# A change to a kernel

A Trainium2 kernel in raw Bass. Each change is traced through the code before it is run; then its result is given, and at the end why.

## The inputs

From the reference program:

~~~python
kernel_name = 'mk_metaformer_d2_conv_nhwc768_r4_f30307'
~~~

The reference program's inputs, by name, type and shape:

~~~text
x: float32 [4, 32, 32, 192]
L0_conv_qkv_w: float32 [576, 192]
L0_conv_qkv_b: float32 [576]
L0_conv_proj_w: float32 [192, 192]
L0_conv_proj_b: float32 [192]
L0_conv_rel_pos_h: float32 [63, 16]
L0_conv_rel_pos_w: float32 [63, 16]
L0_ffn_gate_w: float32 [8, 192]
L0_ffn_gate_bank: float32 [8, 192, 384]
L0_ffn_up_bank: float32 [8, 192, 384]
L0_ffn_down_bank: float32 [8, 384, 192]
L1_conv_qkv_w: float32 [576, 192]
L1_conv_qkv_b: float32 [576]
L1_conv_proj_w: float32 [192, 192]
L1_conv_proj_b: float32 [192]
L1_conv_rel_pos_h: float32 [63, 16]
L1_conv_rel_pos_w: float32 [63, 16]
L1_ffn_ln1_g: float32 [192]
L1_ffn_ln1_b: float32 [192]
L1_ffn_in_w: float32 [576, 192]
L1_ffn_in_b: float32 [576]
L1_ffn_out_w: float32 [192, 192]
L1_ffn_out_b: float32 [192]
L1_ffn_mlp_w1: float32 [192, 768]
L1_ffn_mlp_b1: float32 [768]
L1_ffn_mlp_w2: float32 [768, 192]
L1_ffn_mlp_b2: float32 [192]
L1_ffn_ln2_g: float32 [192]
L1_ffn_ln2_b: float32 [192]
L1_ffn_gate_w: float32 [4, 192]
L1_ffn_gate_b: float32 [4]
L1_ffn_exp_w1: float32 [4, 192, 768]
L1_ffn_exp_b1: float32 [4, 768]
L1_ffn_exp_w2: float32 [4, 768, 192]
L1_ffn_exp_b2: float32 [4, 192]
~~~

## The kernel

This version passes the check below. Parts that the changes do not touch are left out, as marked.

~~~python
from contextlib import ExitStack
import numpy as np
import concourse.bass as bass
from concourse import mybir
F32 = mybir.dt.float32
F16 = mybir.dt.float16
U32 = mybir.dt.uint32
ALU = mybir.AluOpType
ACT = mybir.ActivationFunctionType
AX = mybir.AxisListType
B, SIDE, C, NH, HD = 4, 32, 192, 12, 16
L = SIDE * SIDE
T = B * L
P = 128
TILES = T // P
CHUNK = 512
C0, C1 = P, C - P
GROUPS = 3
GH = NH // GROUPS
GW = GH * HD
KT = L // P
QSIDE = SIDE // 2
Q = QSIDE * QSIDE
PAIRS = B * NH // 2
RING = 3
HALF, HALVES = C // 2, 2 * B
R_REL = 0
R_QK = 64
R_MAX = 96
R_LOW = 97
R_END = R_LOW + HD
# ... lines 32 to 34 left out
class Pool:
# ... lines 36 to 39 left out
    def __exit__(self, *what):
        if what[0] is None:
# ... lines 42 to 63 left out
def layer_norm(nc, name, src, eps, stats, turned_to, ident, gain=None, shift=None, parts=None, inner=None, direct=False):
    with Pool(nc, name) as m:
# ... lines 66 to 74 left out
        with nc.Block() as block:
            @block.vector
            def _(dve):
# ... lines 78 to 95 left out
                if inner is not None:
# ... lines 97 to 109 left out
                if direct:
                    xa_hi, xa_lo, xb = parts
                    def low(n):
                        u, cols = n % 2, slice(n * CHUNK, (n + 1) * CHUNK)
# ... lines 114 to 138 left out
                if parts is not None:
# ... lines 140 to 150 left out
            def _(act):
                for turn in range(1 if inner is None else 2):
                    act.wait_ge(s_chain, MOMENTS * turn + VAR)
                    act.activation(std[:, :], var[:, :], ACT.Sqrt).then_inc(s_std, 1)
                if direct:
                    for n in range(TILES // 4):
                        act.wait_ge(s_turned, n + 3)
                        u, cols = n % 2, slice(n * CHUNK, (n + 1) * CHUNK)
# ... lines 159 to 161 left out
                with act.Fori(0, TILES // 8) as it:
                    for u in range(2):
                        act.wait_ge(s_turned, it * 2 + (u + 3))
                        cols = ts(it * 2 + u, CHUNK)
                        for k, (tile, n) in enumerate(((t0[u], C0), (t1[u], C1))):
                            scale = 1.0 if gain is None else gain[0:n, k:k + 1]
                            bias = 0.0 if shift is None else shift[0:n, k:k + 1]
                            act.activation(turned_to[k][0:n, cols], tile[0:n, :], ACT.Identity,
                                           bias=bias, scale=scale).then_inc(s_f32, 1)
                            if parts is not None:
# ... lines 172 to 174 left out
                        if parts is not None:
# ... lines 176 to 201 left out
def qkv(nc, name, parts, vt, w, scratch, spare=None):
    rel = "rel_h" in w
# ... lines 204 to 207 left out
    with Pool(nc, name) as m:
# ... lines 209 to 221 left out
        s_qk, s_qt, s_hi, s_lo, s_st = m.sem("qk"), m.sem("qt"), m.sem("hi"), m.sem("lo"), m.sem("st")
        s_v, s_vt = m.sem("v"), m.sem("vt")
        s_rel, s_rhi, s_rlo = m.sem("rel"), m.sem("rhi"), m.sem("rlo")
        s_byx = [m.sem(f"byx{k}") for k in range(2)]
        s_rst = [[m.sem(f"rst{k}{u}") for u in range(2)] for k in range(2)]
        if rel:
# ... lines 228 to 234 left out
        vt4 = vt[:, :].rearrange("p (a k f) -> p a k f", a=PAIRS, k=KT)
# ... lines 236 to 240 left out
        def at(c, g):
            return slice(g * T + c * CHUNK, g * T + (c + 1) * CHUNK)
        def store_rel(queue, g, k, b, half, part, bufs):
            rows = scratch["rel"][k, b * NH + g * GH:b * NH + (g + 1) * GH, half, part]
            queue.dma_start(rows.rearrange("h r n -> r h n"),
                            bufs[k][g % 2][C1 * half:C1 * (half + 1), b * L:(b + 1) * L]
                            ).then_inc(s_rst[k][g % 2], 16)
        with nc.Block() as block:
            @block.sync
            def _(sp):
                sp.dma_start(raw_a[:, 0:2 * C], w["wqk"][0:C0, :]).then_inc(s_w, 16)
                sp.dma_start(raw_a[:, 2 * C:W], w["wv"][0:C0, :]).then_inc(s_w, 16)
                for half in range(2):
                    rows = slice(C1 * half, C1 * (half + 1))
                    sp.dma_start(raw_b[rows, 0:2 * C], w["wqk"][C0:C, :]).then_inc(s_w, 16)
                    sp.dma_start(raw_b[rows, 2 * C:W], w["wv"][C0:C, :]).then_inc(s_w, 16)
                sp.dma_start(bqk[:, :], w["bqk"]).then_inc(s_b, 16)
                sp.dma_start(bv[:, :], w["bv"].broadcast_to([P, C])).then_inc(s_b, 16)
                if rel:
                    for k, key in enumerate(("rel_h", "rel_w")):
                        for h in range(GH):
                            sp.dma_start(raw[k][h * HD:(h + 1) * HD, :], w[key]).then_inc(s_tab, 16)
                    sp.dma_start(own[:, :], w["own"]).then_inc(s_tab, 16)
                for b in range(B):
                    for g in range(GROUPS):
                        sp.wait_ge(s_lo, (2 * b + 1) * GROUPS + g + 1)
                        row = (b * GROUPS + g) * GH
                        for s, at_row in ((0, 0), (1, GW)):
                            for part, buf in enumerate((high, low)):
                                sp.dma_start(scratch["qk"][s, row:row + GH, part, :, :],
                                             buf[at_row:at_row + GW, g * T + b * L:g * T + (b + 1) * L]
                                             ).then_inc(s_st, 16)
                if rel:
# ... lines 274 to 280 left out
                if rel:
# ... lines 282 to 285 left out
            def _(pool):
                pool.memset(bl[C1:P, :], 0.0).then_inc(s_zero, 1)
                pool.wait_ge(s_zero, 1)
                pool.memset(scale[0:GW, :], float(HD) ** -0.5).then_inc(s_init, 1)
                pool.memset(scale[GW:P, :], 1.0).then_inc(s_init, 1)
                pool.wait_ge(s_init, 2)
                if not rel:
# ... lines 293 to 302 left out
            def _(pe):
                pe.wait_ge(s_wl, 2)
                pe.wait_ge(s_zero, 1)
                def turned(c, g):
                    cols, wide, n = slice(c * CHUNK, (c + 1) * CHUNK), slice(g * P, (g + 1) * P), c * GROUPS + g
# ... lines 308 to 315 left out
                def values(t):
                    if t >= 4:
                        pe.wait_ge(s_vt, t - 3)
                    bank, tokens = vp[t % 4][:, 0:C], slice(t * P, (t + 1) * P)
# ... lines 320 to 329 left out
                if not rel:
# ... lines 331 to 336 left out
                for g in range(GROUPS):
                    top, rest = high[:, g * T:(g + 1) * T], low[:, g * T:(g + 1) * T]
                    for k in range(2):
                        if k:
                            for part in s_byx:
                                pe.wait_ge(part, (CHUNKS - 1) * GROUPS + g + 1)
                        for qq in range(8):
# ... lines 344 to 346 left out
                            for j in range(4):
                                r = 4 * qq + j
                                reach = slice((SIDE - 1 - r) * GH, (2 * SIDE - 1 - r) * GH)
# ... lines 350 to 361 left out
            def _(dve):
# ... lines 363 to 377 left out
                for c in range(CHUNKS):
                    for j in range(4):
                        t = 4 * c + j
                        dve.wait_ge(s_v, t + 1)
                        b, kt = t // KT, t % KT
                        dve.scalar_tensor_tensor(out=vt4[:, NH // 2 * b:NH // 2 * (b + 1), kt, :],
                                                 in0=vp[t % 4][:, 0:C].rearrange("p (g f) -> p g f", f=2 * HD),
                                                 scalar=1.0 / W_SCALE,
                                                 in1=bv[:, :].rearrange("p (g f) -> p g f", f=2 * HD),
# ... lines 387 to 392 left out
                    if rel and c:
                        turn_low(c - 1)
                    if rel and c == 0:
# ... lines 396 to 401 left out
                    if rel and c == 1:
# ... lines 403 to 406 left out
                if rel:
# ... lines 408 to 415 left out
            def _(act):
# ... lines 417 to 420 left out
                for c in range(CHUNKS):
# ... lines 422 to 430 left out
                    if rel and c == 0:
# ... lines 432 to 434 left out
                        act.activation(th[1][GW:P, :], tab[1][:, :], ACT.Identity).then_inc(s_wh, 1)
                if not rel:
                    return
                for g in range(GROUPS):
                    for k in range(2):
                        old_g, old_k = (g, 0) if k else (g - 1, 1)
                        if old_g >= 0:
                            act.wait_ge(s_rhi, old_g * 16 + 8 * old_k + 8)
                        if g == 2:
                            act.wait_ge(s_rst[k][0], 256)
                        for qq in range(8):
                            n = g * 16 + 8 * k + qq
                            act.wait_ge(s_rel, n + 1)
                            src, out, _ = rel_views(rp[qq % 4], rhi[k][g % 2], rhi[k][g % 2], k, qq)
                            act.activation(out, src, ACT.Identity).then_inc(s_rhi, 1)
                            if old_g >= 0:
                                store_rel(act, old_g, old_k, qq // 2, qq % 2, 0, rhi)
                act.wait_ge(s_rhi, GROUPS * 16)
                for qq in range(8):
                    store_rel(act, GROUPS - 1, 1, qq // 2, qq % 2, 0, rhi)
def row_of(q, r):
    return q.rearrange("p (b u s y x) -> p u y b s x", b=B, u=2, s=2, y=QSIDE)[:, r // QSIDE, r % QSIDE]
def column_of(q, r):
    return q.rearrange("p (n s x y) -> p s x n y", s=2, x=QSIDE, y=QSIDE)[:, r // QSIDE, r % QSIDE]
def row_bank(bank, k, j):
    if k == 0:
        return bank[:, :].rearrange("p (b s j x) -> p j b s x", b=B, s=2, j=4)[:, j]
    return bank[:, j * P:(j + 1) * P].rearrange("p (n y) -> p n y", y=QSIDE)
def rel_views(bank, part, high, k, qq):
    half, first = qq // 4, qq % 4 * 4
    if k == 0:
        src = bank[:, :].rearrange("p (b s m) -> p b s m", b=B, s=2)
        where = [t[:, :].rearrange("p (b u s m) -> p u b s m", b=B, u=2, s=2)[
            :, half, :, :, first * QSIDE:(first + 4) * QSIDE] for t in (part, high)]
    else:
        src = bank[:, :].rearrange("p (j n y) -> p n y j", j=4, y=QSIDE)
        where = [t[:, :].rearrange("p (n s y x) -> p s n y x", s=2, y=QSIDE, x=QSIDE)[
            :, half, :, :, first:first + 4] for t in (part, high)]
    return src, where[0], where[1]
def attention(nc, name, vt, rel, scratch, hot, ident16, by_pool, res, wo, bo, stats=None, room=None, spots=None, spare=None,
# ... lines 475 to 484 stand in the diff
        osb = [m.sb(f"o{u}", CHUNK) for u in range(RING)]
        pr = [[m.sb(f"p{h}{k}", L) for k in range(2)] for h in range(2)]
        mx = m.sb("mx", 2 * KT * 2)
        m32, m16 = m.sb("m32", 2 * KT), m.sb("m16", 2 * KT, F16)
        mrow = [m.sb(f"mrow{u}", P, F16, parts=2 * KT) for u in range(RING)]
        z, rz = m.sb("z", 64, parts=HALF), m.sb("rz", 64, parts=HALF)
        num, inv = ([spare[0:HALF, k * L:(k + 1) * L] for k in range(2)] if spare is not None else
                    [m.sb(f"t{k}", L, parts=HALF)[:, :] for k in range(2)])
        xh, xl = ctx or [m.sb(f"x{k}", HALVES * L, F16, parts=HALF)[:, :] for k in range(2)]
        pw = m.sb("pw", 2 * C, parts=HALF)
        pwh, pwl = (m.sb(n, 2 * C, F16, parts=HALF) for n in ("pwh", "pwl"))
        bias = m.sb("bias", C)
        s_rz = m.sem("rz")
        by_sync = {k: m.sem(f"{k}sync") for k in ("z", "rzst", "numinv")}
        past = by_pool["past"]
        by_pool["past"] += HALVES - 1
        s_mul, s_xh, s_x = m.sem("mul"), m.sem("xh"), m.sem("x")
        s_mul7, s_xh7, s_x7 = ([m.sem(f"{n}{c}") for c in range(2)] for n in ("mullast", "xhlast", "xlast"))
        s_pw, s_pwh, s_pwl, s_bias = m.sem("pw"), m.sem("pwh"), m.sem("pwl"), m.sem("bias")
        s_y, s_add, s_bn = m.sem("y"), m.sem("add"), m.sem("bn")
        heads = scratch["o"].rearrange("a (h c r) n -> (a h) c r n", h=2, c=2)
        zheads = scratch["rz"].rearrange("(h c) n -> h (c n)", c=2)
        sps = [m.ps(f"s{h}", L) for h in range(2)]
        mps = [m.ps(f"m{k}") for k in range(3)]
        ops = m.ps("o")
        s_ones = m.sem("ones")
        s_ld = [m.sem(f"ld{u}") for u in range(RING)]
        s_lm = [m.sem(f"lm{u}") for u in range(RING)]
        s_vs, s_mm, s_mx = m.sem("vs"), m.sem("maxprod"), m.sem("maxima")
        s_chain = m.sem("chain")
        s_m16, s_row, s_qm = m.sem("m16"), m.sem("maxrow"), m.sem("qamax")
# ... lines 516 to 539 stand in the diff
                to = qa[u][:, h * versions * L:(h + 1) * versions * L]
                for part, row in ((0, R_QK), (0, R_QK + HD), (1, R_LOW)):
                    src = scratch["qk"][0, head, part, :, :].rearrange("a r n -> (a r) n").unsqueeze(1)
                    sp.dma_start(to[row:row + HD, :].rearrange("p (v n) -> p v n", v=versions),
                                 src.broadcast_to([HD, versions, L])).then_inc(s_ld[u], 16)
                for k in range(2):
                    for half in range(2):
                        row = R_REL + 2 * QSIDE * k
                        src = scratch["rel"][k, head, half].rearrange("a p r n -> (a p r) n").unsqueeze(1)
                        dst = to[row:row + 2 * QSIDE, :].rearrange("p (u s n) -> p u s n", u=2, s=2)
                        dst = dst[:, half, :, :] if k == 0 else dst[:, :, half, :]
                        sp.dma_start(dst, src.broadcast_to([2 * QSIDE, 2, L])).then_inc(s_ld[u], 16)
        def load_maxima(sp, pair, u):
            for h in range(2):
                head = bass.ds(pair * 2 + h, 1)
                base = 64 * h
                sp.dma_start(km[u][base:base + HD, :],
                             scratch["qk"][1, head, 0, :, :].rearrange("a r n -> (a r) n")).then_inc(s_lm[u], 16)
                src = scratch["qk"][0, head, 0, :, :].rearrange("a r n -> (a r) n").unsqueeze(1)
                sp.dma_start(qm[u][base:base + HD, :].rearrange("p (v n) -> p v n", v=halves),
                             src.broadcast_to([HD, halves, L])).then_inc(s_lm[u], 16)
                if not rel:
                    continue
                src = scratch["rel"][0, head, :, 0].rearrange("a v r n -> (a r) v n")
                sp.dma_start(qm[u][base + HD:base + 2 * HD, :].rearrange("p (v n) -> p v n", v=halves),
                             src).then_inc(s_lm[u], 16)
                for half in range(2):
                    row = base + (2 + half) * HD
                    src = scratch["rel"][1, head, half, 0].rearrange("a r n -> (a r) n").unsqueeze(1)
                    sp.dma_start(qm[u][row:row + QSIDE, :].rearrange("p (v n) -> p v n", v=halves),
# ... lines 570 to 575 stand in the diff
                                 mrow[u][h * KT:(h + 1) * KT, :]).then_inc(s_at[v > 0], 16)
        EARLY = 22
        ROWS = 3
        items, PLAN = [(1, n) for n in range(EARLY, MAXES)] + [(2, n) for n in range(EARLY)], []
        for step in range(1, KT + 1):
            PLAN.append([[items.pop(0) for _ in range(2)] for _ in range(2)])
            if step == ROWS + 1:
                PLAN[-1][0].insert(0, (1, "row"))
        assert not items
        USES = [item for steps in PLAN for step in steps for item in step]
        START = [(0, n) for n in range(MAXES)] + [(1, 0), (1, 1), (0, "row")] + [(1, n) for n in range(2, EARLY)]
        def free(item, pair):
            if item[1] == "row":
                return s_qm, pair + (item[0] + 1)
            return s_mx, (pair + item[0]) * MAXES + (item[1] + 1)
        def use_bank(pe, pair, pos, item, u, skip=()):
            started = pair is None
            g = pos if started else len(START) + len(USES) * u + pos
            if item[1] == "row":
                banks = (pos,)
            else:
                banks = (pos, pos + 1) if item[1] % 2 == 0 else ()
            for before in (b - 3 for b in banks):
                if started:
                    if before >= 0:
                        pe.wait_ge(*free(START[before], 0))
                else:
                    while before >= 0 and USES[before][0] in skip:
                        before -= 3
                    pe.wait_ge(*free(USES[before], pair if before >= 0 else pair - 1))
            bank, q = mps[g % 3], 0 if started else pair
            v = (u + item[0]) % RING
            if item[1] == "row":
                pe.wait_ge(s_m16, q + (item[0] + 1))
                ins = pe.matmul(bank[0:2 * KT, 0:P], m16[:, :], ident16, start=True, stop=True)
                ins.then_inc(s_row, 1)
            else:
                n = item[1]
                h, qi, c = n % 2, n // 4, n // 2 % 2
                rows = slice(64 * h, 64 * h + RANK)
                q0 = (c if rel else 0) * L + qi * P
                ins = pe.matmul(bank[:, :], qm[v][rows, q0:q0 + P], km[v][rows, c * CHUNK:(c + 1) * CHUNK],
                                start=True, stop=True)
# ... lines 619 to 634 stand in the diff
            if kt == 0:
                pe.wait_ge(s_vs, pair * 2 + 2)
                pe.wait_ge(s_o, pair + 1)
            for h in range(2):
                for c in range(2):
                    row = 32 * (2 * h + c)
                    ins = pe.matmul(ops[row:row + 32, :], vs[u][:, (h * KT + kt) * 32:(h * KT + kt + 1) * 32],
                                    pr[h][kt % 2][:, c * CHUNK:(c + 1) * CHUNK], start=kt == 0, stop=kt == KT - 1)
            ins.then_inc(s_pv, 1)
        def pe_pair(pe, turn, pair, u, skip=()):
            pos = 0
            def maxima(steps):
                nonlocal pos
                for item in steps:
                    if item[0] not in skip:
                        if item == (2, 0):
                            pe.wait_ge(s_lm[(u + 2) % RING], (turn + (u + 2) // RING + 1) * (16 * MAX_LOADS) + CONST)
                        use_bank(pe, pair, pos, item, u, skip)
                    pos += 1
            for step in range(1, KT + 1):
                if step < KT:
                    for h in range(2):
                        score(pe, pair, u, h, step)
                elif 1 not in skip:
                    pe.wait_ge(s_ld[(u + 1) % RING], (turn + (u + 1) // RING + 1) * (16 * LOADS) + CONST)
                    for h in range(2):
                        score(pe, pair + 1, (u + 1) % RING, h, 0)
                maxima(PLAN[step - 1][0])
                weigh(pe, pair, u, step - 1)
                maxima(PLAN[step - 1][1])
        def bank_of(u, item):
            return mps[(len(START) + len(USES) * u + USES.index(item)) % 3]
        def dve_max(dve, pair, n, bank):
            dve.wait_ge(s_mm, pair * MAXES + (n + 1))
            dve.tensor_reduce(mx[:, n:n + 1], bank[:, :], AX.X, ALU.max).then_inc(s_mx, 1)
            if n < MAXES - 1:
                return
            dve.wait_ge(s_mx, pair * MAXES + MAXES)
            dve.tensor_reduce(m32[:, :].rearrange("p (h q) -> p h q", h=2),
                              mx[:, :].rearrange("p (q c h) -> p h q c", c=2, h=2),
# ... lines 675 to 677 left out
        def act_row(act, pair, u, bank):
            act.wait_ge(s_row, pair + 1)
            act.activation(mrow[u][:, :], bank[0:2 * KT, 0:P], ACT.Copy).then_inc(s_qm, 1)
        def dve_pair(dve, pair, u, skip=()):
            for item in USES:
                if item[0] not in skip and item[1] != "row":
                    dve_max(dve, pair + item[0], item[1], bank_of(u, item))
        def stage_values(pool, pair, u):
            src = vt[:, ts(pair, KT * 2 * HD)].rearrange("p (k f) -> p k f", k=KT)
            for h in range(2):
                dst = vs[u][:, h * KT * 32:(h + 1) * KT * 32].rearrange("p (k f) -> p k f", k=KT)
                pool.tensor_copy(dst[:, :, 0:HD], src[:, :, h * HD:(h + 1) * HD]).then_inc(s_vs, 1)
        def sums_of(i):
            return row_sums(scratch)[bass.ds(i * (4 * RING), 4 * RING), :].rearrange("r (q n) -> r q n", n=64)
        def load_sums(queue, i, s):
            queue.dma_start(z[:, :], sums_of(i)).then_inc(s["z"], 16)
            for c in range(2):
                queue.dma_start(num[:, c * CHUNK:(c + 1) * CHUNK], heads[bass.ds(i * (2 * RING), 2 * RING), c, 0:HD, :]
                                ).then_inc(s["numinv"], 16)
        def load_inverses(queue, i, done, s, stored):
            queue.wait_ge(s_rz, done)
            queue.dma_start(scratch["rz"][bass.ds(i * (4 * RING), 4 * RING), :].rearrange("r (q n) -> r q n", n=64),
                            rz[:, :]).then_inc(s["rzst"], 16)
            queue.wait_ge(s["rzst"], stored * 16)
            queue.dma_start(inv, zheads[bass.ds(i * (2 * RING), 2 * RING), :].unsqueeze(1).broadcast_to(
                [2 * RING, HD, L])).then_inc(s["numinv"], 16)
# ... lines 704 to 706 left out
        def project(pe):
            pe.wait_ge(s_pwl, 1)
            pe.wait_ge(s_e, PAIRS * 16)
            for i in range(TILES // 2):
                b = i // (KT // 2)
                if i % (KT // 2) == 0 and b < B - 1:
                    pe.wait_ge(s_x, 2 * b + 2)
                elif b == B - 1 and i % 2 == 0:
                    pe.wait_ge(s_x, HALVES - 1)
                    pe.wait_ge(s_x7[i % (KT // 2) // 2], 1)
                if i >= 4:
                    pe.wait_ge(s_add, i - 3)
                bank = yp[i % 4]
                for t in range(2 * i, 2 * i + 2):
                    out = bank[:, t % 2 * C:(t % 2 + 1) * C]
                    for j in range(2):
                        at = slice((2 * b + j) * L + t % KT * P, (2 * b + j) * L + (t % KT + 1) * P)
                        w = slice(j * C, (j + 1) * C)
                        pe.matmul(out, xh[:, at], pwh[:, w], start=j == 0, stop=False)
                        pe.matmul(out, xh[:, at], pwl[:, w], start=False, stop=False)
                        ins = pe.matmul(out, xl[:, at], pwh[:, w], start=False, stop=j == 1)
                ins.then_inc(s_y, 1)
        def add(dve, i):
            dve.wait_ge(s_y, i + 1)
            if i % 2 == 0:
                dve.wait_ge(s_bias, i // 2 + 1)
            cols = slice(2 * i * C, 2 * (i + 1) * C)
            dve.scalar_tensor_tensor(out=res[:, cols], in0=yp[i % 4][:, 0:2 * C], scalar=1.0 / W_SCALE,
                                     in1=res[:, cols], op0=ALU.mult, op1=ALU.add).then_inc(s_add, 1)
            if i:
                moments(dve, i - 1)
        def moments(dve, i):
            if stats is None:
                return
            dve.wait_ge(s_add, i + 1)
            for t in range(2 * i, 2 * i + 2):
                dve.bn_stats(stats[:, ts(t, 6)], res[:, ts(t, C)]).then_inc(s_bn, 1)
        def scale_last(engine, c):
            cols = slice(c * CHUNK, (c + 1) * CHUNK)
            engine.wait_ge(by_sync["numinv"], 48)
            engine.tensor_tensor(num[:, cols], num[:, cols], inv[:, cols], ALU.mult).then_inc(s_mul7[c], 1)
        def low_last(engine, c):
            cols, at = slice(c * CHUNK, (c + 1) * CHUNK), slice((HALVES - 1) * L + c * CHUNK,
                                                                (HALVES - 1) * L + (c + 1) * CHUNK)
            engine.wait_ge(s_xh7[c], 1)
            engine.tensor_tensor(xl[:, at], num[:, cols], xh[:, at], ALU.subtract).then_inc(s_x7[c], 1)
        yp = [sps[k // 2][:, k % 2 * CHUNK:(k % 2 + 1) * CHUNK] for k in range(4)]
        LAST = PAIRS // RING - 1
        LATE = [()] * (RING - 2) + [(2,), (1, 2)]
        with nc.Block() as block:
            @block.sync
            def _(sp):
# ... lines 759 to 764 stand in the diff
                        sp.dma_start(ka[u][R_REL:R_QK, h * L:(h + 1) * L], hot).then_inc(s_ld[u], 16)
                    load(sp, u, u)
                def refill(it, u, last):
                    place_rows(sp, it * RING + (u - 1), (u - 1) % RING)
                    if not last:
                        load_maxima(sp, it * RING + (u + 1), (u + 1) % RING)
                    sp.wait_ge(s_s, it * (16 * RING) + 16 * (u + 1 - RING))
                    load(sp, it * RING + u, u)
                first_maxima(0)
                first_load(0)
                first_maxima(1)
                place_rows(sp, 0, 0)
                first_load(1)
                first_maxima(2)
                first_load(2)
                load_maxima(sp, RING, 0)
                place_rows(sp, 1, 1)
                with sp.Fori(1, LAST) as it:
                    for u in range(RING):
                        refill(it, u, False)
                for u in range(RING):
                    refill(LAST, u, u == RING - 1)
                place_rows(sp, PAIRS - 1, RING - 1)
                sp.wait_ge(s_x, HALVES - 1)
                for u in range(RING):
                    sp.wait_ge(s_st[u], 16 * (PAIRS // RING + 1))
                load_sums(sp, HALVES - 1, by_sync)
                load_inverses(sp, HALVES - 1, HALVES, by_sync, 1)
            @block.gpsimd
            def _(pool):
                for u in range(RING):
                    stage_values(pool, u, u)
                pool.wait_ge(s_pw, 3 * 16)
                for n in range(TILES // 4):
                    tiles = res[:, 4 * n * C:4 * (n + 1) * C].rearrange("p (t f) -> p t f", t=4)
                    pool.tensor_tensor(tiles, tiles, bias[:, :].unsqueeze(1).broadcast_to([P, 4, C]),
                                       ALU.add).then_inc(s_bias, 1)
                with pool.Fori(1, PAIRS // RING) as it:
                    for u in range(RING):
                        pool.wait_ge(s_pv, it * (KT * RING) + KT * (u + 1 - RING))
                        stage_values(pool, it * RING + u, u)
                    for u in range(RING):
                        pool.wait_ge(s_st[u], it * 16 + 16)
                    load_sums(pool, it - 1, by_pool)
                    load_inverses(pool, it - 1, it, by_pool, it + past)
                    pool.wait_ge(by_pool["numinv"], it * 48 + past * 48)
                    pool.tensor_tensor(num, num, inv, ALU.mult).then_inc(s_mul, 1)
                    pool.wait_ge(s_mul, it)
                    pool.tensor_copy(xh[:, ts(it - 1, L)], num).then_inc(s_xh, 1)
                    pool.wait_ge(s_xh, it)
                    pool.tensor_tensor(xl[:, ts(it - 1, L)], num, xh[:, ts(it - 1, L)], ALU.subtract).then_inc(s_x, 1)
                    pool.wait_ge(s_x, it)
                scale_last(pool, 1)
                low_last(pool, 1)
            @block.tensor
            def _(pe):
                pe.wait_ge(s_ones, ONES)
                pe.wait_ge(s_lm[0], 16 * MAX_LOADS + CONST)
                for pos, item in enumerate(START):
                    if item == (1, 0):
                        pe.wait_ge(s_lm[1], 16 * MAX_LOADS + CONST)
                    use_bank(pe, None, pos, item, 0)
                pe.wait_ge(s_ld[0], 16 * LOADS + CONST)
                score(pe, 0, 0, 0, 0, first=True)
                score(pe, 0, 0, 1, 0, first=True)
                with pe.Fori(0, LAST) as it:
                    for u in range(RING):
                        pe_pair(pe, it, it * RING + u, u)
                for u in range(RING):
                    pe_pair(pe, LAST, LAST * RING + u, u, LATE[u])
                project(pe)
            @block.vector
            def _(dve):
                for u in range(RING):
                    ones = vs[u][:, :].rearrange("p (k f) -> p k f", f=32)
# ... lines 840 to 847 stand in the diff
                dve.wait_ge(s_pwh, 1)
                dve.scalar_tensor_tensor(out=pwl[:, :], in0=pw[:, :], scalar=W_SCALE, in1=pwh[:, :],
                                         op0=ALU.mult, op1=ALU.subtract).then_inc(s_pwl, 1)
                for pos, item in enumerate(START):
                    if item[1] != "row":
                        dve_max(dve, item[0], item[1], mps[pos % 3])
                for u in range(RING):
                    dve_pair(dve, u, u)
                with dve.Fori(1, LAST) as it:
                    for u in range(RING):
                        if u == 1:
                            invert(dve, by_pool, it + past)
                        dve_pair(dve, it * RING + u, u)
                for u in range(RING):
                    if u == 1:
                        invert(dve, by_pool, LAST + past)
                    dve_pair(dve, LAST * RING + u, u, LATE[u])
                for i in range(TILES // 2):
                    if i == 4:
                        invert(dve, by_sync, 1)
                    if i == 8:
                        scale_last(dve, 0)
                        low_last(dve, 0)
                    add(dve, i)
                moments(dve, TILES // 2 - 1)
                dve.wait_ge(s_add, TILES // 2)
            @block.scalar
            def _(act):
                def exp(pair, kt, h):
                    act.wait_ge(s_s, pair * 16 + (2 * kt + h + 1))
                    if kt >= 2:
                        act.wait_ge(s_pv, pair * KT + (kt - 1))
                    act.activation(pr[h][kt % 2][:, :], sps[h][:, :], ACT.Exp).then_inc(s_e, 1)
                def sums(turn, pair, u):
                    act.wait_ge(s_pv, pair * KT + KT)
                    act.wait_ge(s_st[u], (turn + 1) * 16)
                    act.activation(osb[u][:, :], ops[:, :], ACT.Copy).then_inc(s_o, 1)
                def store(pair, u):
                    act.wait_ge(s_o, pair + 2)
                    act.dma_start(scratch["o"][bass.ds(pair, 1)].rearrange("a p n -> (a p) n"),
                                  osb[u][:, :]).then_inc(s_st[u], 16)
                def act_pair(turn, pair, u, first=False, last=False):
                    for kt in range(KT):
                        for h in range(2):
                            exp(pair, kt, h)
                            if kt == ROWS + 1 and h == 0 and not last:
                                act_row(act, pair + 1, (u + 1) % RING, bank_of(u, (1, "row")))
# ... lines 895 to 903 left out
                act_row(act, 0, 0, mps[START.index((0, "row")) % 3])
# ... lines 905 to 917 left out
def row_sums(scratch):
    return scratch["o"].rearrange("a (s r) n -> (a s) r n", r=32)[:, HD, :]
E8 = 8
class Gates:
    def __init__(self, m, xt, w, experts, iota, bias=None, b2=None):
# ... lines 923 to 925 left out
        self.gb = m.sb("gb", experts) if bias is not None else None
        self.b2s = m.sb("b2", experts * C) if b2 is not None else None
        self.logits, self.value, self.comb, self.scaled = (
            m.sb(n, TILES * E8) for n in ("logits", "value", "comb", "scaled"))
        self.one = m.sb("one", TILES)
# ... lines 931 to 937 left out
        self.loads = 2 + (bias is not None) + (b2 is not None)
        self.count = (4 if bias is None else 2) + 10 + 5 + (3 if bias is None else 2) + 2
        self.count += 4 * experts if b2 is not None else 0
# ... lines 941 to 946 left out
    def load(self, act):
# ... lines 948 to 950 left out
        if self.bias is not None:
            act.dma_start(self.gb[:, :], self.bias.broadcast_to([P, self.experts])).then_inc(self.s_gw, 16)
        if self.b2 is not None:
# ... lines 954 to 973 left out
    def begin(self, dve, turned, s_free):
# ... lines 975 to 979 left out
        for i in range(2):
# ... lines 981 to 983 left out
            for t in range(4):
                to, psum = dst[:, t, :, 0:self.experts], src[:, t, :, 0:self.experts]
                if self.bias is None:
# ... lines 987 to 998 left out
    def steps(self, dve, chunk, res):
# ... lines 1000 to 1007 left out
        one = self.few[:, :]
# ... lines 1009 to 1011 left out
        key = value if self.bias is None else self.cube(self.key[:, :])
        def softmax():
            link(dve.tensor_copy(self.val[:, :], self.value[:, ts(chunk, 4 * E8)]))
            if self.bias is None:
# ... lines 1016 to 1038 left out
        def weights():
            link(dve.tensor_reduce(one, picked, AX.X, ALU.add))
            if self.bias is None:
# ... lines 1042 to 1046 left out
        def biases():
            for e in range(self.experts if self.b2 is not None else 0):
# ... lines 1049 to 1057 left out
def feed_forward(nc, name, parts, room, res, blocks, mt, w_up, w_down, ident, gate_bank=None, b_up=None, gate=None,
                 b_down=None, stats=None, final=None):
    gated = gate_bank is not None
# ... lines 1061 to 1069 left out
    with Pool(nc, name) as m:
# ... lines 1071 to 1078 left out
        bu = m.sb("bu", blocks * mt) if b_up is not None else None
        bd = m.sb("bd", C) if b_down is not None else None
# ... lines 1081 to 1090 left out
        n_b = (b_up is not None) + (b_down is not None)
# ... lines 1092 to 1099 left out
        def cut(blk):
            return slice(blk * bw, (blk + 1) * bw)
        with nc.Block() as block:
            @block.sync
            def _(sp):
                if b_up is not None:
                    sp.dma_start(bu[:, :], b_up).then_inc(s_b, 16)
                if b_down is not None:
# ... lines 1108 to 1119 left out
                if final is not None:
# ... lines 1121 to 1139 left out
            def _(pe):
                def rise(it, c, blk, first):
# ... lines 1142 to 1144 left out
                    for k in range(mt):
                        pe.wait_ge(s_h32 if gated else s_hh, unit(it, c, blk, k) + 1)
                        n = (c * blocks + blk) * mt + k
                        w = slice((blk * mt + k) * P, (blk * mt + k + 1) * P)
# ... lines 1149 to 1156 left out
                def fall(it, c, blk):
# ... lines 1158 to 1160 left out
                    for t in range(4):
                        for k in range(mt):
                            w = slice((blk * mt + k) * C, (blk * mt + k + 1) * C)
                            x = slice(k * CHUNK + t * P, k * CHUNK + (t + 1) * P)
# ... lines 1165 to 1169 left out
                def one_turn(it, first):
                    last = None if first else LAST_BLOCK
                    for c in range(per_turn):
                        for blk in range(blocks):
                            rise(it, c, blk, first)
                            if last is not None:
# ... lines 1176 to 1186 left out
            def _(act):
# ... lines 1188 to 1204 left out
                def one_turn(it, first):
                    last = None if first else LAST_UNIT
                    for c in range(per_turn):
                        for blk in range(blocks):
# ... lines 1209 to 1213 left out
                            for k in range(mt):
# ... lines 1215 to 1217 left out
                                if gated:
# ... lines 1219 to 1221 left out
                                    if last is not None:
# ... lines 1223 to 1244 left out
            def _(dve):
                def split_low(blk):
# ... lines 1247 to 1252 left out
                    cols = slice(blk * mt * C, (blk + 1) * mt * C)
                    dve.scalar_tensor_tensor(out=dl[:, cols], in0=raw_d[blk % 2][:, :], scalar=W_SCALE,
                                             in1=dh[:, cols], op0=ALU.mult, op1=ALU.subtract).then_inc(s_wl, 1)
                def low_part(it, c, blk, k):
# ... lines 1257 to 1260 left out
                    cols = slice(k * CHUNK, (k + 1) * CHUNK)
                    dve.tensor_tensor(hl[q % 2][:, cols], h32[:, i * CHUNK:(i + 1) * CHUNK], hh[q % 2][:, cols],
                                      ALU.subtract).then_inc(s_hl, 1)
                def collect(it, c, blk):
# ... lines 1265 to 1267 left out
                    for t in range(4):
# ... lines 1269 to 1271 left out
                        if gates is None:
# ... lines 1273 to 1280 left out
                def finish(chunk):
                    if final is not None:
                        cols = ts(chunk, 4 * C)
                        dve.tensor_tensor(res[:, cols], res[:, cols], final[0][:, cols], ALU.add).then_inc(s_fin, 1)
                    elif stats is not None:
# ... lines 1286 to 1288 left out
                def one_turn(it, first):
                    last, late = (None, None) if first else (LAST_BLOCK, LAST_UNIT)
                    for c in range(per_turn):
                        steps = gates.steps(dve, it * per_turn + c, res) if gates else []
                        for blk in range(blocks):
# ... lines 1294 to 1296 left out
                            for k in range(mt):
                                n = unit(it, c, blk, k)
                                i = q * mt + k
                                if gated:
# ... lines 1301 to 1306 left out
                                    if steps and blk < 2:
                                        steps.pop(0)()
                                    if late is not None:
# ... lines 1310 to 1313 left out
                            if last is not None:
                                collect(it, *last)
                            while steps and blk == (1 if gated else 0):
                                steps.pop(0)()
# ... lines 1318 to 1322 left out
                if bd is not None:
# ... lines 1324 to 1337 left out
def routed_experts(nc, name, res, rows, room, wide, stats, eps, ident, a, scratch, sent, experts, mt, w_gate, gate_bank,
# ... lines 1339 to 1349 left out
    xn, yd = scratch["xn"], scratch["yd"]
    with Pool(nc, name) as m:
# ... lines 1352 to 1366 left out
        one, low_one = m.sb("one", TILES), m.sb("lowone", TILES)
# ... lines 1368 to 1377 left out
        by_pick = rows[:, :].bitcast(F16)[:, 0:PAIR * SLOTS]
        at = PAIR * SLOTS
        hh = [half[0][:, at + u * mt * SPAN:at + (u + 1) * mt * SPAN] for u in range(2)]
        hl = [half[0][:, at + (2 + u) * mt * SPAN:at + (3 + u) * mt * SPAN] for u in range(2)]
        at = (PAIR * SLOTS + 1) // 2
        fetched = [room[1][:, at + u * 2 * C:at + (u + 1) * 2 * C] for u in range(AHEAD)]
        done = [rows[:, at + u * 2 * C:at + (u + 1) * 2 * C] for u in range(AHEAD)]
        at = PAIR * P
        rest = wide[:, :].bitcast(F16)
        xhi, xlo, xb = ([rest[:, at + (2 * k + u) * SPAN:at + (2 * k + u + 1) * SPAN] for u in range(2)] for k in range(3))
        at = (at + 6 * SPAN) // 2
# ... lines 1389 to 1393 left out
        turned, units, sums = banks[0:2], banks[2:6], banks[6:8]
# ... lines 1395 to 1408 left out
        def cut(blk):
            return slice(blk * bw, (blk + 1) * bw)
        def per_token(t):
            return t.unsqueeze(2).broadcast_to([P, TILES, experts])
        with nc.Block() as block:
            @block.sync
            def _(sp):
# ... lines 1416 to 1432 left out
                for n in range(T // CHUNK):
                    sp.wait_ge(s_norm, 4 * n + 4)
                    sp.dma_start(xn[n * CHUNK:(n + 1) * CHUNK, :].rearrange("(t p) f -> p t f", p=P),
                                 rows[:, n * 4 * C:(n + 1) * 4 * C].rearrange("p (t f) -> p t f", t=4)).then_inc(s_xn, 16)
# ... lines 1437 to 1447 left out
            def _(pool):
# ... lines 1449 to 1472 left out
                for n in range(T // CHUNK):
                    for k, tile in enumerate((rows, wide)):
# ... lines 1475 to 1480 left out
            def _(pe):
# ... lines 1482 to 1490 left out
                for n in range(T // CHUNK):
# ... lines 1492 to 1494 left out
                    for j in range(4):
                        t = 4 * n + j
                        pe.transpose(t0[n % 2][:, j * P:(j + 1) * P], rows[:, t * C:t * C + C0], ident)
                        ins = pe.transpose(t1[n % 2][0:C1, j * P:(j + 1) * P], rows[:, t * C + C0:(t + 1) * C], ident)
# ... lines 1499 to 1517 left out
                for k in range(PAIR):
                    one_lo, cols = lo_hot[:, k * P:(k + 1) * P], slice(k * SLOTS, (k + 1) * SLOTS)
                    pe.matmul(lists[:, 0:SLOTS], one_lo, by_place[:, cols], start=k == 0, stop=k == PAIR - 1)
                pe.wait_ge(s_picks, 1)
                for k in range(PAIR):
                    one_lo, cols = lo_hot[:, k * P:(k + 1) * P], slice(k * SLOTS, (k + 1) * SLOTS)
                    ins = pe.matmul(lists[:, P:P + SLOTS], one_lo, by_pick[:, cols], start=k == 0, stop=k == PAIR - 1)
                ins.then_inc(s_list, 1)
                def transposes(b):
# ... lines 1527 to 1530 left out
                    for j in range(2):
                        src, cols = fetched[b % AHEAD][:, j * C:(j + 1) * C], slice(j * P, (j + 1) * P)
# ... lines 1533 to 1551 left out
                def fall(b, e):
# ... lines 1553 to 1556 left out
                    for j in range(2):
                        for k in range(mt):
                            x = slice(k * SPAN + j * P, k * SPAN + (j + 1) * P)
# ... lines 1560 to 1578 left out
            def _(act):
# ... lines 1580 to 1589 left out
                for n in range(T // CHUNK):
                    act.wait_ge(s_turn, n + 1)
                    cols = slice(n * CHUNK, (n + 1) * CHUNK)
# ... lines 1593 to 1638 left out
            def _(dve):
# ... lines 1640 to 1655 left out
                for t in range(TILES):
                    dve.tensor_scalar(rows[:, t * C:(t + 1) * C], res[:, t * C:(t + 1) * C], mean[:, t:t + 1],
                                      rstd[:, t:t + 1], ALU.subtract, ALU.mult).then_inc(s_norm, 1)
                def split_low(blk):
# ... lines 1660 to 1666 left out
                    cols = slice(blk * mt * C, (blk + 1) * mt * C)
# ... lines 1668 to 1749 left out
                def low_part(n):
                    b, k = n // mt, n % mt
                    dve.wait_ge(s_hh, n + 1)
                    cols = slice(k * SPAN, (k + 1) * SPAN)
# ... lines 1754 to 1769 left out
                for n in range(T // CHUNK):
                    dve.wait_ge(s_back[n], 128)
                    for k, tile in enumerate((rows, wide)):
                        if k:
                            dve.wait_ge(s_add, 8 * n + 4)
                        for t in range(4 * n, 4 * n + 4):
                            cols = slice(t * C, (t + 1) * C)
# ... lines 1777 to 1783 left out
def turn(nc, name, src, parts, ident):
    xa_hi, xa_lo, xb = parts
    with Pool(nc, name) as m:
# ... lines 1787 to 1789 left out
        with nc.Block() as block:
# ... lines 1791 to 1801 left out
            def _(act):
                for n in range(TILES // 4):
                    act.wait_ge(s_t, n + 1)
                    cols = slice(n * CHUNK, (n + 1) * CHUNK)
# ... lines 1806 to 1808 left out
            def _(dve):
                for n in range(TILES // 4):
                    cols = slice(n * CHUNK, (n + 1) * CHUNK)
# ... lines 1812 to 1815 left out
def build(nc, a, out, stop=99):
    with ExitStack() as ctx:
# ... lines 1818 to 1824 left out
        iota, cols = sb("iota", 8), sb("cols", 8)
        stats = sb("stats", TILES * 6)
        scratch = {
            "qk": nc.dram_tensor("qk_parts", [2, B * NH, 2, HD, L], F16, kind="Internal").ap(),
            "rel": nc.dram_tensor("rel_parts", [2, B * NH, 2, 2, QSIDE, L], F16, kind="Internal").ap(),
            "o": nc.dram_tensor("o_sums", [B * NH // 2, P, CHUNK], F32, kind="Internal").ap(),
            "xn": nc.dram_tensor("normed_rows", [T, C], F32, kind="Internal").ap(),
            "yd": nc.dram_tensor("expert_rows", [(2 * T // SPAN + 7) * SPAN, C], F32, kind="Internal").ap(),
            "rz": nc.dram_tensor("rz_rows", [2 * B * NH, CHUNK], F32, kind="Internal").ap(),
# ... lines 1834 to 1867 left out
        def conv(l):
# ... lines 1869 to 1871 left out
            stages.append(lambda: qkv(nc, l + "qkv", thirds(y), vt, w, scratch, hidden))
            stages.append(lambda: attention(nc, l + "att", vt, True, scratch, a["hot"], ident16[:, :], by_pool, x, a[f"{l}_wo"],
                                            a[f"{l}_bo"], stats, room, a["spots"], spare=y[:, T:T + 2 * L]))
        conv("c0")
        stages.append(lambda: routed_experts(nc, "f0", x, y, xt, vt, stats, 1e-5, idn, a, scratch, sent, 8, 3,
# ... lines 1877 to 1879 left out
        def hidden_qkv():
            with nc.sbuf_tensor("f1_parts", [P, TILES * C], F32) as wide:
                layer_norm(nc, "h", y, 1e-5, stats, xt, idn, gain=cols[:, 0:2], shift=cols[:, 2:4],
                           parts=thirds(wide), inner=x)
                qkv(nc, "f1qkv", thirds(wide), vt, w1, scratch)
        stages.append(hidden_qkv)
        stages.append(lambda: attention(nc, "f1att", vt, False, scratch, None, ident16[:, :], by_pool, y, a["f1_wo"], a["f1_bo"],
# ... lines 1887 to 1896 left out
def _attn(inputs, l, qkv_w, qkv_b, proj_w, proj_b):
# ... lines 1898 to 1900 left out
    groups = [slice(GW * g, GW * (g + 1)) for g in range(GROUPS)]
# ... lines 1902 to 1909 left out
def host_arrays(inputs):
# ... lines 1911 to 1940 left out
    a["own"] = (np.arange(GW)[:, None] // HD == np.arange(GH)[None]).astype(np.float32) * np.float32(HD ** 0.5)
    token = np.arange(L)
    row, column = (np.equal.outer(np.arange(QSIDE), t) for t in (token % Q // QSIDE, token % QSIDE))
    a["hot"] = np.concatenate([row, row, column, column]).astype(np.float16)
    wide = np.equal.outer(np.arange(SIDE), token % Q % QSIDE + token // Q % 2 * QSIDE)
    a["spots"] = np.concatenate([row, wide]).astype(np.float16)
# ... lines 1947 to 1959 left out
~~~

## The check

Each version is built for the chip and then run in the instruction-level simulator with its race detector on. The run must end, and the outputs must be finite and agree with the reference within bounds. A version can fail by a data race, a semaphore race, a deadlock, NaN or inf, wrong values, a read of memory that it has not written, or a refusal by the build. The simulator fills memory that was never written with NaN and refuses most reads of bytes that still belong to an earlier tile. The race detector takes semaphore waits and drains, with what follows from them, as order. Queue order serves between TensorE's matmuls and transposes, except in the row-tile case below; on another engine it does not order a compute instruction's write after an earlier compute instruction's read, whatever the distance. It also counts as data races, when nothing orders them, two engines on one PSUM bank and 32-partition quadrant, reads included; two matmuls from different row tiles of one tiling mode into one bank and quadrant; and two Pool instructions in which different Q7 cores both read or both write the same 16 partitions, the cores being counted from each operand's start partition. A wait on an engine's compute instruction covers its earlier compute instructions. Most reads of SBUF or PSUM bytes last written under another tensor's name are refused, padding included.

## Change 1, to the kernel above

~~~diff
--- before.py
+++ after.py
@@ -475,10 +475,12 @@
               ctx=None):
     with Pool(nc, name) as m:
         versions = QUARTERS if rel else 1
+        LOW = P // 2
+        CHUNK_ROWS = ((0, 0), (1, LOW))
         qa = room or [m.sb(f"qa{u}", 2 * L, F16) for u in range(RING)]
         ka = [m.sb(f"ka{u}", 2 * L, F16) for u in range(RING)]
         halves = 2 if rel else 1
-        RANK = 64 if rel else HD
+        RANK = 64 if rel else 3 * HD
         qm = [m.sb(f"qm{u}", halves * L, F16) for u in range(RING)]
         km = [m.sb(f"km{u}", L, F16) for u in range(RING)]
         vs = [m.sb(f"vs{u}", 2 * KT * 32) for u in range(RING)]
@@ -516,24 +518,27 @@
         s_s, s_e, s_pv = m.sem("scores"), m.sem("exp"), m.sem("pv")
         s_o, s_at = m.sem("out"), [m.sem(f"maxplaced{k}") for k in range(2)]
         s_st = [m.sem(f"st{u}") for u in range(RING)]
-        LOADS = 3 + (2 * 7 if rel else 3)
+        LOADS = 3 + 2 * 7 if rel else 12
         CONST = 2 * 16 if rel else 0
         MAX_LOADS = 2 * (5 if rel else 2)
         MAXES = 2 * 2 * KT
-        ONES = 2 * RING + (0 if rel else 2 * RING)
+        ONES = 2 * RING if rel else 5 * RING
         def queries(h, version, first, count):
             at = (h * versions + version) * L + first
             return slice(at, at + count)
         def load(sp, pair, u):
             heads = bass.ds(pair * 2, 2)
-            for part, row in ((0, R_QK), (1, R_QK + HD), (0, R_LOW)):
-                sp.dma_start(ka[u][row:row + HD, :].rearrange("p (h n) -> p h n", h=2),
-                             scratch["qk"][1, heads, part, :, :].rearrange("h r n -> r h n")).then_inc(s_ld[u], 16)
+            for base in (R_QK,) if rel else (0, LOW):
+                for part, row in ((0, base), (1, base + HD), (0, base + R_LOW - R_QK)):
+                    sp.dma_start(ka[u][row:row + HD, :].rearrange("p (h n) -> p h n", h=2),
+                                 scratch["qk"][1, heads, part, :, :].rearrange("h r n -> r h n")).then_inc(s_ld[u], 16)
             if not rel:
-                for part, row in ((0, R_QK), (0, R_QK + HD), (1, R_LOW)):
-                    sp.dma_start(qa[u][row:row + HD, :].rearrange("p (h n) -> p h n", h=2),
-                                 scratch["qk"][0, heads, part, :, :].rearrange("h r n -> r h n")
-                                 ).then_inc(s_ld[u], 16)
+                for c, base in CHUNK_ROWS:
+                    cols = slice(c * CHUNK, (c + 1) * CHUNK)
+                    for part, row in ((0, base), (0, base + HD), (1, base + R_LOW - R_QK)):
+                        sp.dma_start(qa[u][row:row + HD, :].rearrange("p (h n) -> p h n", h=2)[:, :, cols],
+                                     scratch["qk"][0, heads, part, :, cols].rearrange("h r n -> r h n")
+                                     ).then_inc(s_ld[u], 16)
                 return
             for h in range(2):
                 head = bass.ds(pair * 2 + h, 1)
@@ -570,6 +575,14 @@
                                  src.broadcast_to([QSIDE, halves, L])).then_inc(s_lm[u], 16)
         def place_rows(sp, pair, u):
             sp.wait_ge(s_qm, pair + 1)
+            if not rel:
+                for c, base in CHUNK_ROWS:
+                    row = base + R_MAX - R_QK
+                    for h in range(2):
+                        tiles = slice(h * KT + c * KT // 2, h * KT + (c + 1) * KT // 2)
+                        sp.dma_start(qa[u][row:row + 1, queries(h, 0, c * CHUNK, CHUNK)],
+                                     mrow[u][tiles, :]).then_inc(s_at[0], 16)
+                return
             for v in range(versions):
                 for h in range(2):
                     sp.dma_start(qa[u][R_MAX:R_MAX + 1, queries(h, v, 0, L)],
@@ -619,16 +632,17 @@
                 ins.then_inc(s_mm, 1)
         def score(pe, pair, u, h, kt, first=False):
             if kt == 0:
-                pe.wait_ge(s_at[0], (pair + 1) * 32)
+                pe.wait_ge(s_at[0], (pair + 1) * (32 if rel else 64))
             if not first:
                 pe.wait_ge(s_e, pair * 16 + (2 * kt + h - 1))
             version = kt * P // Q if rel else 0
             if rel and kt == Q // P:
                 pe.wait_ge(s_at[1], (pair + 1) * (32 * (versions - 1)))
             kcol = slice(h * L + kt * P, h * L + (kt + 1) * P)
-            for c in range(2):
-                ins = pe.matmul(sps[h][:, c * CHUNK:(c + 1) * CHUNK], ka[u][0:R_END, kcol],
-                                qa[u][0:R_END, queries(h, version, c * CHUNK, CHUNK)], start=True, stop=True)
+            for c, base in CHUNK_ROWS:
+                rows = slice(0, R_END) if rel else slice(base, base + R_END - R_QK)
+                ins = pe.matmul(sps[h][:, c * CHUNK:(c + 1) * CHUNK], ka[u][rows, kcol],
+                                qa[u][rows, queries(h, version, c * CHUNK, CHUNK)], start=True, stop=True)
             ins.then_inc(s_s, 1)
         def weigh(pe, pair, u, kt):
             pe.wait_ge(s_e, pair * 16 + (2 * kt + 2))
@@ -759,6 +773,8 @@
                 def first_maxima(u):
                     for h in range(2 if rel else 0):
                         sp.dma_start(km[u][64 * h + HD:64 * h + 64, :], spots).then_inc(s_lm[u], 16)
+                    if not rel:
+                        sp.wait_ge(s_ones, ONES)
                     load_maxima(sp, u, u)
                 def first_load(u):
                     for h in range(2 if rel else 0):
@@ -840,8 +856,9 @@
                     dve.memset(ones[:, :, HD:32], 1.0).then_inc(s_ones, 1)
                     dve.memset(ka[u][R_MAX:R_MAX + 1, :], 1.0).then_inc(s_ones, 1)
                     if not rel:
-                        for buf in (qa, ka):
-                            dve.memset(buf[u][R_REL:R_QK, :], 0.0).then_inc(s_ones, 1)
+                        dve.memset(ka[u][R_MAX - R_QK:R_MAX - R_QK + 1, :], 1.0).then_inc(s_ones, 1)
+                        for t in (qm, km):
+                            dve.memset(t[u][:, :], 0.0).then_inc(s_ones, 1)
                 for u in range(RING):
                     dve.sem_inc(s_st[u], 16)
                 dve.sem_inc(s_o, 1)
~~~

### Trace

1. The hunks, in order.
- H1: adds `LOW = 64` and `CHUNK_ROWS = ((0, 0), (1, 64))`. Non-rel `RANK` goes from 16 to 48, which sets the rows of `qm`/`km` read by the maxima matmul.
- H2: non-rel `LOADS` goes from 6 to 12 and `ONES` from 12 to 15. `load` writes `ka` at bases 0 and 64, and `qa` per chunk; semaphore `s_ld`.
- H3: non-rel `place_rows` issues four DMAs from `mrow` into `qa` rows 32 and 96; semaphore `s_at[0]`.
- H4: `score` waits on `s_at[0]` for 64 per pair and contracts rows `base:base+49` into `sps[h]`.
- H5: `first_maxima` waits on `s_ones >= ONES` when not rel.
- H6: DVE memsets. Rows 0:64 of `qa` and `ka` are no longer zeroed, `ka` row 32 is set to 1, and `qm` and `km` are zeroed whole; semaphore `s_ones`.

2. Is the rel path altered? `3 + 2 * 7 if rel else 12` parses as 17 for rel, as before. `ONES` is 6, the `ka` base is `R_QK`, the rows are 64, 80 and 64+33=97=`R_LOW`, and `score` uses `0:R_END`. The c0 attention issues the same instructions as before.

3. Non-rel row layout. `R_LOW - R_QK` = 33, `R_END - R_QK` = 113-64 = 49 and `R_MAX - R_QK` = 32.
- `ka` base 0: hi at 0:16, lo at 16:32, hi at 33:49. Row 32 comes from the new memset.
- `ka` base 64: rows 64:80, 80:96 and 97:113. Row 96 comes from the old memset `ka[u][R_MAX:R_MAX + 1, :]`.
- `qa` with c=0: rows 0:16, 16:32, 33:49, columns h*1024+0:512.
- `qa` with c=1: rows 64:80, 80:96, 97:113, columns h*1024+512:1024.
- `score` with c=0 reads rows 0:49 at `queries(h,0,0,512)`; with c=1 it reads rows 64:113 at `queries(h,0,512,512)`.

Apart from the max rows, which step 5 covers, every byte read has a writer in `load` or in a memset. The zeroing that was removed covered rows 0:64. Rows 49:64 are now outside both contractions, so no unwritten byte is read. The products are khi·qhi + klo·qhi + khi·qlo + 1·max, as in the old layout.

4. `s_ld` count: 2×3 `ka` DMAs plus 2×3 `qa` DMAs make 12 = `LOADS`, which is 192 per load. PE waits for 192 at the start. In `pe_pair` at turn 0, u=2, it waits on `s_ld[0]` for (0+1+1)·192 = 384, the second load of slot 0. On the last turn (7), u=1, it waits on `s_ld[2]` for 8·192, and slot 2 is loaded 8 times. The refill of slot u at `it`=1, u=0 follows `s_s >= 48-32 = 16`, which is all the scores of pair 0, so the old reads of rows 0:49 and 64:113 are done first.

5. `place_rows`. For c=0, `tiles` is h*8+0:4 and the destination is row 32, 512 columns. For c=1, `c * KT // 2` = 4 gives h*8+4:8 and row 96. Four partitions of 128 fill 512 columns, the same shape as the old 8×128 into 1024, and tile qi lands on queries qi·128.
- Count: four DMAs give 64 per pair, and the wait `(pair + 1) * 64` is 64 for pair 0 and 1536 for pair 23.
- Can pair p+1's increments meet pair p's wait? `place_rows(p+1)` needs `s_qm >= p+2`. That needs the row matmul `(1,"row")`, issued in `pe_pair(p)` at step 4, after `score(p,·,0)` has passed its `s_at` wait. For pair 1 the row item also sits in `pe_pair(0)`, since `START` holds only `(0,"row")`. The wait can be met by pair p's four DMAs only.
- Is the max row overwritten while an older pair still reads it? Slot u was last read by pair p-3, whose scores precede that row matmul on TensorE, and `s_row` then `s_qm` carry the order to SP.

6. `s_ones`: five increments per slot (ones, row 96, row 32, `qm`, `km`) over 3 slots give 15 = `ONES`. SP now waits for 15 before `load_maxima` writes `qm`/`km`, which orders the zeroing before the DMAs. The printed memsets wait on nothing, so no cycle forms. SP's first `ka` loads also follow that wait, and they avoid rows 32 and 96 anyway. The memset starts at partition 32, a quadrant start, on an fp16 SBUF tile. Its DVE neighbours write other rows or other tensors.

7. Maxima with `RANK` = 48. Rows 0:48 are read for h=0 and rows 64:112 for h=1. Rows 16:48 and 80:112 are zero in both operands, so the product is unchanged and finite. `load_maxima` rewrites only 16 rows per head, so the zeros persist.
- Row tiles: h alternates with n, so consecutive matmuls come from row tiles 0 and 64 into `mps[g % 3]`. Bank g is reused at g+3 by the other tile.
- Is that ordered? For even n, `use_bank` waits `free` for `pos-3` and `pos-2`, which covers both this item's bank and the next item's. For a maxima item `free` is `s_mx`, which DVE raises after `s_mm`. At START pos 4 the waits are `s_mx>=2` and `s_mx>=3`, and these release the banks of pos 4 and pos 5. The reuse is semaphore-ordered.

8. Score matmuls in two row tiles. The Trainium skill, "PSUM — Partial Sum Buffer", warns that different row tiles may not write one bank at once.
- `sps[h]` holds 1024 fp32 values. c=0 (tile 0) writes columns 0:512 and c=1 (tile 64) writes 512:1024, so each bank always has the same tile. This rests on `m.ps` aligning to banks; its body is left out.
- Reuse of `sps[h]` waits on `s_e`. Pair 0, kt=1, h=0 waits for 1, which is exp(0,0).
- Operand start and `lhsT`/`rhs` partitions match at 0 or 64, with K=49 ≤ 64. The Trainium skill, "TensorE: Matmul & The Clock Gate", asks that the tile position match the start partitions, and it does.

9. Does one `then_inc(s_s)` on the c=1 matmul cover c=0 from another row tile? The check says a wait on an engine's compute instruction covers its earlier compute instructions, and the same TensorE page reports matmuls finishing in program order. The exp read of both banks is therefore covered.
- Scores write `sps`, maxima write `mps` and `weigh` writes `ops`, so no two row tiles meet in one bank.
- `project` reuses the `sps` banks after `s_e >= 384`, which follows all scores.

10. Space: no buffer grows. f1att passes no `room`, so `qa` comes from `m.sb`, and the new accesses to `qa` and `ka` stay within rows 0:113, which were used before.

11. No step found a fault: the counts 12, 15 and 64 match their increments, every read row has a writer, and banks stay separate per row tile. The riskiest new access is the pair of score matmuls from row tiles 0 and 64, which `sps[h][:, c * CHUNK:(c + 1) * CHUNK]` keeps in separate banks. Next is the `qm`/`km` zeroing, closed by `sp.wait_ge(s_ones, ONES)`. The remaining risk is a race report across row tiles or a build refusal in unprinted code. The forecast is a pass.

Verdict before the run: it passes the check (chance of passing: 82 in 100).

### Result

The version passed the check.

## Why change 1 passed

A near version failed with a data race:

~~~text
PsumBankConflict: PSUM bank conflict (core 0): PE WRITE(c0att_s0) and the earlier PE WRITE(c0att_s0) both use PSUM bank 0, partitions 0-31, and nothing orders them: the earlier instruction is PE instruction #880 and engine PE is only synchronized with PE instructions through #876. PSUM collision: two Tensor Engine matmuls from different row tiles (stationary operands at SBUF partitions 0 and 64, tiling mode 64x128) write the same PSUM bank quadrant (partitions 0-127 and 0-127) without ordering. The PE array runs different row tiles of one tiling mode concurrently; on trn2 this is NRT error 1004 (PSUM_COLLISION) at 4 or more fp32 columns per matmul and silently wrong sums at 1-2 columns.
[cut]
~~~

From that version to this one:

~~~diff
--- before.py
+++ after.py
@@ -640,13 +640,8 @@
                 pe.wait_ge(s_at[1], (pair + 1) * (32 * (versions - 1)))
             kcol = slice(h * L + kt * P, h * L + (kt + 1) * P)
-            if rel:
-                steps = ((slice(0, R_QK), 0, True), (slice(R_QK, R_END), 1, True),
-                         (slice(R_QK, R_END), 0, False), (slice(0, R_QK), 1, False))
-            else:
-                steps = [(slice(base, base + R_END - R_QK), c, None) for c, base in CHUNK_ROWS]
-            for rows, c, opens in steps:
+            for c, base in CHUNK_ROWS:
+                rows = slice(0, R_END) if rel else slice(base, base + R_END - R_QK)
                 ins = pe.matmul(sps[h][:, c * CHUNK:(c + 1) * CHUNK], ka[u][rows, kcol],
-                                qa[u][rows, queries(h, version, c * CHUNK, CHUNK)],
-                                start=opens is not False, stop=opens is not True)
+                                qa[u][rows, queries(h, version, c * CHUNK, CHUNK)], start=True, stop=True)
             ins.then_inc(s_s, 1)
         def weigh(pe, pair, u, kt):
~~~

The easiest place to break was `score`, where the non-rel path now issues matmuls from two row tiles, with stationary operands at SBUF partitions 0 and 64. The deciding rule is in the Trainium skill, "PSUM — Partial Sum Buffer": different row tiles may not write one bank at the same time. The message states the same rule.

`for c, base in CHUNK_ROWS` ties each tile to one chunk, and `sps[h][:, c * CHUNK:(c + 1) * CHUNK]` gives each chunk 512 fp32 columns, one 2 KiB bank. Base 0 always writes the first bank and base 64 the second. For rel, `rows = slice(0, R_END)` keeps one contraction of 113 rows per bank.

The near version split the rel contraction into `slice(0, R_QK)` and `slice(R_QK, R_END)` and accumulated both into each bank. Chunk 0 was opened by rows 0:64 and closed by rows 64:113, with no wait between them. The message names `c0att_s0`, bank 0 and partitions 0 and 64, which likely means `(slice(0, R_QK), 0, True)` and `(slice(R_QK, R_END), 0, False)`. Queue order does not order those two. The near version's non-rel pairing equals this version's.

The simulator pass settles nothing about the chip; this version on hardware is not run.

The trace in hindsight. Step 8 decided it: in `score` each bank of `sps[h]` is written by one row tile, which is the property the near version lost. Step 2 supplied the other half, since rel `score` stays on `0:R_END`.

Two sentences of the trace are too wide. Step 9 says that no two row tiles meet in one bank, and step 11 says that banks stay separate per row tile. The maxima write each `mps` bank from both tiles, and there the `s_mx` waits of step 7 keep order. Step 7's "reused at g+3 by the other tile" also fails around a row item: in `START`, `(1, 0)` at position 32 and `(1, 2)` at position 35 use one bank and one tile. The waits hold in both cases, so the forecast stands.

Step 8 rested on the left-out body of `m.ps` for bank alignment. The pass settles this in the simulator. It also settles the doubts of step 11, a race report across row tiles or a build refusal, and the alternating tiles into `mps[g % 3]` from step 7.

To carry over. When a change moves matmul operands to a second start partition such as 64, list for each PSUM bank which row tiles write it. Two row tiles of one tiling mode may share a bank and quadrant only with a wait or an explicit drain between them, and this includes the two halves of one accumulation group.
